# A change to a kernel

A Trainium2 kernel in raw Bass. Each change is traced through the code before it is run; then its result is given, and at the end why.

## The kernel

This version passes the check below. Parts that the changes do not touch are left out, as marked.

~~~python
from contextlib import ExitStack
import concourse.bass as bass
from concourse import mybir
ALU = mybir.AluOpType
ACT = mybir.ActivationFunctionType
AX = mybir.AxisListType
F32 = mybir.dt.float32
BF16 = mybir.dt.bfloat16
F32R = mybir.dt.float32r
I32 = mybir.dt.int32
U32 = mybir.dt.uint32
LN_EPS = 1e-5
# ... lines 13 to 20 left out
def fusion_program(nc, x, txt, ln1_g, ln1_b, w_patch, b_patch, ln2_g, ln2_b, cls_token, pos_emb,
                   w_attn, w_proj, gate_w, w1, b1, w2, b2, out):
    B, C, HH, _ = x.shape
    S, E = txt.shape[1:]
    PS = 16
    G = HH // PS
    T = 1 + G * G + S
# ... lines 28 to 30 left out
    EC = E // 128
    H, DK = 16, E // 16
    X, _, F = w1.shape
    FC = F // 128
    SLOT = 128
# ... lines 36 to 38 left out
    RES = E
    NOBODY = 1 << 20
    RING = 4
# ... lines 42 to 47 stand in the diff
    with ExitStack() as ctx:
        def sb(name, shape, dt=F32):
            return ctx.enter_context(nc.sbuf_tensor(name, shape, dt))
        def sem(name):
            return ctx.enter_context(nc.semaphore(name))
# ... lines 53 to 57 left out
        rows = rows_room[0:T, 0:B * E].rearrange("p (b n) -> p b n", b=B)
        w2_last = rows_room[:, 0:FC * E].rearrange("p (c d) -> p c d", c=FC)
        def carver(room):
            taken = [0]
            def carve(width):
                taken[0] += width
                assert taken[0] <= room.shape[1]
                return room[:, taken[0] - width:taken[0]]
            return carve
        carve = carver(experts[:, 3:X, :].rearrange("p e n -> p (e n)"))
        px = carve(C * PS * HH).rearrange("p (c n) -> p c n", c=C)[0:R]
        pxn = carve(2 * PD).rearrange("p (s n) -> p s n", s=2)[0:R]
        w_patch_sb = carve(PC * E).rearrange("p (c e) -> p c e", c=PC)
# ... lines 71 to 78 stand in the diff
        pxT = carve(2 * PC * R).rearrange("p (s c r) -> p s c r", s=2, c=PC)
        pz = carve(2 * E).rearrange("p (s n) -> p s n", s=2)[0:R]
        b_patch_sb = carve(E)[0:1]
        ones_row = carve(R)[0:1]
        ln2_g_bc = carve(E)[0:R]
        ln2_b_bc = carve(E)[0:R]
        pos_bc = carve(G * E).rearrange("p (w n) -> p w n", w=G)[0:R]
        cls_pos = carve(2 * E).rearrange("p (s n) -> p s n", s=2)[0:1]
# ... lines 87 to 94 stand in the diff
        carve = carver(work[:, :])
        in_slot = carve(B * SLOT // 2).bitcast(BF16).rearrange("p (b s) -> p b s", b=B)[0:T]
        tagged = carve(B * (2 + PIECES) * NBLK // 2).bitcast(BF16)\
            .rearrange("p (b f k) -> p b f k", b=B, f=2 + PIECES)[0:T]
        carve = carver(work[:, :])
# ... lines 100 to 102 left out
        blk_in = carve(RING * 2 * E).rearrange("p (s n) -> p s n", s=RING)
        act_up = sb("act_up", [128, FC, SLOT], F32R)
# ... lines 105 to 114 stand in the diff
        b2_bc = attn_w[:, 0:X * E].rearrange("p (x e) -> p x e", x=X)
        gate_sb = sb("gate_sb", [128, EC, X])
        b1T = sb("b1T", [128, X * FC])
        ident = sb("ident", [128, 128])
        ident_bf = sb("ident_bf", [T, T], BF16)
        mask_bf = sb("mask_bf", [T, HG, T], BF16)
# ... lines 121 to 126 stand in the diff
        px_six = sb("px_six", [R, G, C, 6])
        pz_six = sb("pz_six", [R, G, 6])
# ... lines 129 to 133 left out
        six2 = sb("six2", [T, 2, 6])
        mv1 = sb("mv1", [T, B, 2])
# ... lines 136 to 143 stand in the diff
        lsum = sb("lsum", [T, B])
        lkey = sb("lkey", [T, B, X])
        lfirst = sb("lfirst", [T, B])
        chosen = sb("chosen", [T, B, X])
# ... lines 148 to 175 left out
        bank = [ctx.enter_context(nc.psum_tensor(f"bank{i}", [128, 512], F32)) for i in range(8)]
# ... lines 177 to 187 left out
        st_x2 = [sem("st_x2_0"), sem("st_x2_1")]
        ld_blk = [sem(f"ld_blk{s}") for s in range(RING)]
        ld_b2 = sem("ld_b2")
        st_out = [sem("st_out0"), sem("st_out1")]
# ... lines 192 to 198 stand in the diff
        px_T = sem("px_T")
        px_Tcopied = sem("px_Tcopied")
# ... lines 201 to 203 left out
        pz_normed = sem("pz_normed")
# ... lines 205 to 216 left out
        xn_scaled = sem("xn_scaled")
        xn_ready = sem("xn_ready")
# ... lines 219 to 228 stand in the diff
        max_done = sem("max_done")
        shifted = sem("shifted")
        exp_done = sem("exp_done")
        pT_ps = sem("pT_ps")
        pT_copied = sem("pT_copied")
# ... lines 234 to 241 stand in the diff
        ln2_stats = sem("ln2_stats")
        ln2_pool = sem("ln2_pool")
        ln2_rstd = sem("ln2_rstd")
        x2n_ready = sem("x2n_ready")
        x2T_ps = sem("x2T_ps")
        x2T_copied = sem("x2T_copied")
        logit_ps = sem("logit_ps")
        logit_kept = sem("logit_kept")
# ... lines 250 to 276 left out
        LN1_EARLY, PEELED = 2, 4
        later = -(-(B - 2 * LN1_EARLY) // PEELED)
        LN1_GROUPS = [range(2 * n, 2 * n + 2) for n in range(LN1_EARLY)] + \
            [range(n, min(n + later, B)) for n in range(2 * LN1_EARLY, B, later)]
        PATCH_LOADS = 16 * (3 * (PC // C) + 1)
        def attention_steps(eng, step):
            for s in range(PEELED):
                step(s, s % 2)
# ... lines 285 to 296 stand in the diff
                                     tags[:, :, first:last].unsqueeze(3).to_broadcast(shape), ALU.mult)
        def proj_scale(eng, w):
            z = pz[:, w % 2, :]
            eng.wait_ge(pz_normed, w + 1)
            eng.tensor_tensor(z, z, ln2_g_bc, ALU.mult).then_inc(pz_scaled, 1)
            eng.wait_ge(pz_scaled, w + 1)
# ... lines 303 to 314 stand in the diff
        @block.sync
        def _(sp):
# ... lines 317 to 329 left out
            sp.dma_start(gate_sb[:, :, :], gate_w.rearrange("(k p) x -> p k x", p=128)).then_inc(ld_const, 16)
            sp.dma_start(b1_nat[:, :], b1.rearrange("x (c p) -> (x c) p", p=128)).then_inc(ld_const, 16)
            sp.dma_start(rows[T - S:T, :, :], txt.rearrange("b s e -> s b e")).then_inc(ld_txt, 16)
            sp.wait_ge(cls_done, 1)
            sp.dma_start(rows[0:1, :, :], cls_pos[:, 0:1, :].to_broadcast([1, B, E])).then_inc(ld_txt, 16)
# ... lines 335 to 362 left out
        def _(pool):
# ... lines 364 to 398 left out
            pool.iota(tags[:, :, 1], pattern=[[0, B]], base=0, channel_multiplier=1,
                      allow_small_or_imprecise_dtypes=True).then_inc(pool_const, 1)
            def rstd(mv, rs, chain, base):
                n, m, _ = mv.shape
                pool.tensor_tensor(rs[:, :, 1], mv[:, :, 1], eps[0:n, 0:m], ALU.add).then_inc(chain, 1)
                pool.wait_ge(chain, base + 1)
                pool.tensor_tensor(rs[:, :, 0], rs[:, :, 1], minus_half[0:n, 0:m], ALU.pow).then_inc(chain, 1)
                pool.wait_ge(chain, base + 2)
                return pool.tensor_tensor(rs[:, :, 1], mv[:, :, 0], rs[:, :, 0], ALU.mult)
            def patch_rstd(w):
                pool.wait_ge(px_stats, w + 1)
                rstd(pmv[:, w:w + 1, :], prs[:, w:w + 1, :], px_pool, 2 * w).then_inc(px_rstd, 1)
            patch_rstd(0)
            patch_rstd(1)
            for w in range(G + 2):
                if w >= 2:
                    pool.wait_ge(pz_stats, w - 1)
                    rstd(zmv[:, w - 2:w - 1, :], zrs[:, w - 2:w - 1, :], pz_pool, 2 * (w - 2)).then_inc(pz_rstd, 1)
# ... lines 417 to 424 left out
                if 2 <= w < G + 1:
                    proj_scale(pool, w - 2)
# ... lines 427 to 433 stand in the diff
                rstd(mv1[:, g, :], rs1[:, g, :], ln1_pool, 3 * n).then_inc(ln1_pool, 1)
                pool.wait_ge(ln1_pool, 3 * n + 3)
            def normalise(n, par):
                pool.tensor_tensor(xn[:, par, :], rows[:, n, :],
                                   rs1[:, n, 0:1].to_broadcast([T, E]), ALU.mult).then_inc(xn_scaled, 1)
                pool.wait_ge(xn_scaled, n - 1)
                pool.tensor_tensor(xn[:, par, :], xn[:, par, :],
# ... lines 441 to 460 stand in the diff
                if k >= RING:
                    pool.wait_ge(blk_done, k - RING + 1)
# ... lines 463 to 474 left out
            for par in range(2):
                pool.wait_ge(st_x2[par], 8 * B)
# ... lines 477 to 487 left out
        def _(act):
# ... lines 489 to 498 left out
            act.wait_ge(pool_const, 3)
            act.activation(unused[:, :], eps[0:1, 0:1], ACT.Identity)
            act.wait_ge(ld_patch, PATCH_LOADS)
            def patch_evict(w, par):
# ... lines 503 to 505 left out
                for c in range(PC):
                    src = bank[2 * par + c // 3][:, (c % 3) * R:(c % 3 + 1) * R]
                    ins = act.activation(pxT[:, par, c, :], src, ACT.Identity,
                                         bias=pg[:, 1, c // 2, c % 2:c % 2 + 1],
                                         scale=pg[:, 0, c // 2, c % 2:c % 2 + 1])
                ins.then_inc(px_Tcopied, 1)
            loop_by(2, act, G, patch_evict)
            for n in range(3 * EC + EC):
# ... lines 514 to 516 left out
                act.activation(dst, bank[6][:, 0:EC * 128].rearrange("p (k n) -> p k n", k=EC),
                               ACT.Copy).then_inc(wT_copied, 1)
# ... lines 519 to 586 stand in the diff
                act.activation(lexp[:, part, :], lexp[:, part, :], ACT.Exp).then_inc(l_exp, 1)
            act.activation(unused[:, :], ones_f[0:1, 0:1], ACT.Gelu)
# ... lines 589 to 616 left out
        def _(pe):
# ... lines 618 to 626 left out
            def patch_mm(w, par):
                pe.wait_ge(px_Tcopied, w + 1)
                if not early(w, 2):
                    pe.wait_ge(pz_normed, w - 1)
# ... lines 631 to 653 left out
                ins.then_inc(wT_ps, 1)
            pe.wait_ge(wT_copied, 4 * EC)
# ... lines 656 to 816 stand in the diff
            pe.matmul(bank[4][0:T, last], before[:, :], picks[:, last], start=False, stop=True)
            pe.matmul(bank[5][0:T, last], ones_bf[:, :], picks[:, last], start=False, stop=True).then_inc(rank_ps, 1)
# ... lines 819 to 885 left out
        def _(dve):
            patches = px.rearrange("r c (p w q) -> r c w p q", p=PS, w=G)
            def patch_stats(w):
# ... lines 889 to 894 left out
                dve.bn_aggr(pmv[:, w, :], px_six[:, w, :, :]).then_inc(px_stats, 1)
            def patch_norm(w):
# ... lines 897 to 899 left out
                dve.tensor_scalar(pxn[:, w % 2, :].rearrange("r (c p q) -> r c p q", c=C, p=PS),
                                  patches[:, :, w], prs[:, w, 0:1], prs[:, w, 1:2],
                                  ALU.mult, ALU.subtract).then_inc(px_norm, 1)
            def proj_stats(w):
                dve.wait_ge(pz_ps, w + 1)
                dve.bn_stats(pz_six[:, w, :], bank[4 + w % 2][0:R, 0:E]).then_inc(pz_chain, 1)
                dve.wait_ge(pz_chain, w + 1)
                dve.bn_aggr(zmv[:, w, :], pz_six[:, w, :]).then_inc(pz_stats, 1)
            def proj_norm(w):
                dve.wait_ge(pz_rstd, w + 1)
                if w >= 2:
# ... lines 911 to 916 stand in the diff
                if w < G:
# ... lines 918 to 931 left out
            dve.wait_ge(ld_tok, 16 * G)
            def ln1_statistics(n):
                entries = LN1_GROUPS[n]
                for b in entries:
                    ins = dve.bn_stats(six1[:, b, :], rows[:, b, :])
                ins.then_inc(ln1_chain, 1)
                dve.wait_ge(ln1_chain, n + 1)
                for b in entries:
                    ins = dve.bn_aggr(mv1[:, b, :], six1[:, b, :])
                ins.then_inc(ln1_stats, 1)
# ... lines 942 to 944 left out
            for b in LN1_GROUPS[0]:
                dve.tensor_scalar(xn[:, b, :], rows[:, b, :], rs1[:, b, 0:1], rs1[:, b, 1:2],
                                  ALU.mult, ALU.subtract).then_inc(xn_ready, 1)
            steps = [0]
            def then(*results):
                for ins in results:
# ... lines 951 to 963 stand in the diff
                then(dve.tensor_reduce(lfirst[:, first:last], key, AX.X, ALU.min))
                then(dve.tensor_tensor(pick, key, lfirst[:, first:last].unsqueeze(2).to_broadcast([T, n, X]),
                                       ALU.is_equal))
                if first:
# ... lines 968 to 1028 stand in the diff
                    subtract_largest(1)
# ... lines 1030 to 1054 stand in the diff
            dve.wait_ge(rank_ps, 1)
# ... lines 1056 to 1146 left out
            first = {}
# ... lines 1148 to 1164 left out
            last = {}
# ... lines 1166 to 1176 left out
def kernel(**inputs):
# ... lines 1178 to 1190 left out
    shape = (images, tokens, inputs["txt"].shape[2])
# ... lines 1192 to 1195 left out
~~~

## The check

Each version is built for the chip and then run in the instruction-level simulator with its race detector on. The run must end, and the outputs must be finite and agree with the reference within bounds. A version can fail by a data race, a semaphore race, a deadlock, NaN or inf, wrong values, a read of memory that it has not written, or a refusal by the build. The simulator fills memory that was never written with NaN and refuses most reads of bytes that still belong to an earlier tile. The race detector takes semaphore waits and drains, with what follows from them, as order. Queue order serves between TensorE's matmuls and transposes, except in the row-tile case below; on another engine it does not order a compute instruction's write after an earlier compute instruction's read, whatever the distance. It also counts as data races, when nothing orders them, two engines on one PSUM bank and 32-partition quadrant, reads included; two matmuls from different row tiles of one tiling mode into one bank and quadrant; and two Pool instructions in which different Q7 cores both read or both write the same 16 partitions, the cores being counted from each operand's start partition. A wait on an engine's compute instruction covers its earlier compute instructions. Most reads of SBUF or PSUM bytes last written under another tensor's name are refused, padding included.

## Change 1, to the kernel above

~~~diff
--- before.py
+++ after.py
@@ -42,6 +42,7 @@
     PIECES = 3
     HG = 4
     NG = H // HG
+    PAIRS = 4
     token_rows = nc.dram_tensor("token_rows", [B * T, 2 * E], F32)
     patch_rows = nc.dram_tensor("patch_rows", [G, R, E], F32)
     out_rows = out.rearrange("b t d -> (b t) d")
@@ -71,8 +72,8 @@
         w_nat = carve(4 * EC * E).rearrange("p (n e) -> p n e", n=4 * EC)
         b1_nat = carve(128)[0:X * FC]
         carve = carver(w1_ring[:, :, :].rearrange("p s n -> p (s n)"))
-        probs = carve(2 * H * T).rearrange("p (s h t) -> p s h t", s=2, h=H)[0:T]
-        probsT = carve(H * T).rearrange("p (h t) -> p h t", h=H)[0:T]
+        probs = carve(H * T).rearrange("p (j i t) -> p j i t", j=PAIRS, i=HG)[0:T]
+        probsT = carve(H * T).rearrange("p (j c v t) -> p j c v t", j=PAIRS, c=EC, v=2)[0:T]
         WORK = 5120
         work = sb("work", [128, WORK])
         carve = carver(work[:, :])
@@ -87,8 +88,10 @@
         carve = carver(work[:, :])
         xn = carve(2 * E).rearrange("p (s n) -> p s n", s=2)[0:T]
         xnT = carve(2 * EC * T).rearrange("p (s k t) -> p s k t", s=2, k=EC)
-        v_aug = carve(2 * H * (DK + 1)).rearrange("p (s h d) -> p s h d", s=2, h=H)[0:T]
-        o_sb = carve(E)[0:T]
+        v_pad = carve(2 * H * 2 * DK).rearrange("p (s g u d) -> p s g u d", s=2, g=H // 2, u=4)[0:T]
+        q_sb = carve(EC * T).rearrange("p (c t) -> p c t", c=EC)
+        k_pair = carve(2 * EC * T).rearrange("p (c v t) -> p c v t", c=EC, v=2)
+        rsum = carve(EC * T)
         oT = carve(EC * T).rearrange("p (k t) -> p k t", k=EC)
         x2 = carve(4 * E).rearrange("p (s n) -> p s n", s=2)[0:T]
         x2T = carve(EC * T).rearrange("p (k t) -> p k t", k=EC)
@@ -105,10 +108,6 @@
         act_low = sb("act_low", [128, FC, SLOT], F32R)
         w2_up = sb("w2_up", [128, FC, E], F32R)
         w2_low = sb("w2_low", [128, FC, E], F32R)
-        qk_up, qk_low = [v[:, :, :].rearrange("p c t -> p (c t)")[:, 0:2 * EC * T]
-                         .rearrange("p (n k t) -> p n k t", n=2, k=EC) for v in (act_up, act_low)]
-        heads_up, heads_low = [v[:, :, :].rearrange("p c e -> p (c e)")[:, 0:H * T]
-                               .rearrange("p (k h t) -> p k h t", k=EC, h=H // EC) for v in (w2_up, w2_low)]
         attn_w = sb("attn_w", [128, EC * 3 * E + EC * E])
         w_attnT = attn_w[:, 0:EC * 3 * E].rearrange("p (k n) -> p k n", k=EC)
         w_projT = attn_w[:, EC * 3 * E:].rearrange("p (k n) -> p k n", k=EC)
@@ -121,6 +120,8 @@
         before = sb("before", [T, T], BF16)
         ones_bf = sb("ones_bf", [T, T], BF16)
         head_of = sb("head_of", [128, H // EC])
+        in_pair = sb("in_pair", [128, 2])
+        ones_pair = sb("ones_pair", [T, 2, 2 * DK])
         minus_half = sb("minus_half", [128, B])
         eps = sb("eps", [128, B])
         pg = sb("pg", [128, 2, C, PC // C])
@@ -136,8 +137,7 @@
         rs1 = sb("rs1", [T, B, 2])
         mv2 = sb("mv2", [T, 2, 2])
         rs2 = sb("rs2", [T, 2, 2])
-        smax = sb("smax", [T, 2, H])
-        rsum = sb("rsum", [T, H])
+        smax = sb("smax", [T, PAIRS, HG])
         logits = sb("logits", [T, B, X])
         lmax = sb("lmax", [T, B])
         lexp = sb("lexp", [T, B, X])
@@ -192,7 +192,9 @@
         pool_const = sem("pool_const")
         pool_chain = sem("pool_chain")
         cls_done = sem("cls_done")
+        v_zero = sem("v_zero")
         v_ones = sem("v_ones")
+        pairs_known = sem("pairs_known")
         px_stats = sem("px_stats")
         px_rstd = sem("px_rstd")
         px_norm = sem("px_norm")
@@ -219,10 +221,8 @@
         xnT_ps = sem("xnT_ps")
         xnT_copied = sem("xnT_copied")
         qk_ps = sem("qk_ps")
-        qk_upper = sem("qk_upper")
-        qk_split = sem("qk_split")
-        heads_upper = sem("heads_upper")
-        heads_lower = sem("heads_lower")
+        q_copied = sem("q_copied")
+        k_copied = sem("k_copied")
         v_ps = sem("v_ps")
         v_copied = sem("v_copied")
         scores_ps = sem("scores_ps")
@@ -234,8 +234,6 @@
         pv_ps = sem("pv_ps")
         rsum_done = sem("rsum_done")
         o_done = sem("o_done")
-        oT_ps = sem("oT_ps")
-        oT_copied = sem("oT_copied")
         proj_ps = sem("proj_ps")
         resid_done = sem("resid_done")
         ln2_chain = sem("ln2_chain")
@@ -285,12 +283,8 @@
             with eng.Fori(2, B // 2 - 1) as i:
                 step(2 * i, 0)
                 step(2 * i + 1, 1)
-            for s in range(B - 2, B + 3):
+            for s in range(B - 2, B + 2):
                 step(s, s % 2)
-        def side_by_side(eng, heads, qk, c):
-            shape = [128, H // EC, T]
-            return eng.tensor_tensor(heads[:, c, :, :], qk[:, 1, c, :].bitcast(F32).unsqueeze(1).to_broadcast(shape),
-                                     head_of[:, :].unsqueeze(2).to_broadcast(shape), ALU.mult)
         def tag(eng, first, last):
             shape = [T, B, last - first, NBLK]
             return eng.tensor_tensor(tagged[:, :, first:last, :], in_blk[:, :, :].unsqueeze(2).to_broadcast(shape),
@@ -303,12 +297,6 @@
             eng.tensor_tensor(z, z, pos_bc[:, w, :], ALU.add).then_inc(pz_done, 1)
         def entry(n):
             return n if not isinstance(n, int) or 0 <= n < B else None
-        def probsT_bank(b, g):
-            return bank[2 + g] if closing(b) else bank[6 + g % 2]
-        def logit_bank(r):
-            return bank[7] if closing(r) else bank[1]
-        def closing(b):
-            return isinstance(b, int) and b >= B - 2
         def early(index, least):
             return isinstance(index, int) and index < least
         block = ctx.enter_context(nc.Block())
@@ -427,7 +415,12 @@
             for par in range(2):
                 pool.wait_ge(st_patch[par], 8 * G)
             pool.wait_ge(ld_txt, 32)
-            pool.memset(v_aug[:, :, :, :], 1.0).then_inc(v_ones, 1)
+            pool.memset(v_pad[:, :, :, :, :], 0.0).then_inc(v_zero, 1)
+            pool.memset(ones_pair[:, :, :], 0.0).then_inc(v_zero, 1)
+            pool.wait_ge(v_zero, 2)
+            for v in range(2):
+                ins = pool.memset(ones_pair[:, v, v * DK:(v + 1) * DK], 1.0)
+            ins.then_inc(v_ones, 1)
             def ln1_rstd(n):
                 g = slice(LN1_GROUPS[n].start, LN1_GROUPS[n].stop)
                 pool.wait_ge(ln1_stats, n + 1)
@@ -441,20 +434,17 @@
                                    rs1[:, n, 1:2].to_broadcast([T, E]), ALU.subtract).then_inc(xn_ready, 1)
             for n in range(LN1_EARLY):
                 ln1_rstd(n)
+            pool.wait_ge(xn_ready, LN1_EARLY)
             def attention(s, par):
-                ahead, f, r = entry(s + 2), entry(s), entry(s - 3)
-                if r is not None:
-                    pool.wait_ge(ln2_stats, r + 1)
-                    rstd(mv2[:, 1 - par:2 - par, :], rs2[:, 1 - par:2 - par, :], ln2_pool, 2 * r).then_inc(ln2_rstd, 1)
-                if f is not None:
-                    pool.wait_ge(qk_split, f + 1)
-                    for c in range(EC):
-                        side_by_side(pool, heads_low, qk_low, c).then_inc(heads_lower, 1)
+                ahead, b = entry(s + 2), entry(s - 1)
                 if ahead is not None:
                     pool.wait_ge(xnT_ps, s + 1)
                     normalise(ahead, par)
                 if isinstance(s, int) and s + LN1_EARLY < len(LN1_GROUPS):
                     ln1_rstd(s + LN1_EARLY)
+                if b is not None:
+                    pool.wait_ge(ln2_stats, b + 1)
+                    rstd(mv2[:, 1 - par:2 - par, :], rs2[:, 1 - par:2 - par, :], ln2_pool, 2 * b).then_inc(ln2_rstd, 1)
             attention_steps(pool, attention)
             last_row = pool.to_reg(B * T - 1)
             def load_block(k):
@@ -519,68 +509,77 @@
             act.wait_ge(wT_ps, 4 * EC + 1)
             act.activation(b1T[:, :], bank[6][:, 0:X * FC], ACT.Copy).then_inc(wT_copied, 1)
             act.wait_ge(v_ones, 1)
+            act.wait_ge(pairs_known, 1)
+            A, V, OX = bank[0], bank[1], bank[7]
             def copy_xnT(n, par):
                 act.wait_ge(xnT_ps, n + 1)
                 if not early(n, 2):
                     act.wait_ge(v_ps, n - 1)
-                act.activation(xnT[:, par, :, :], bank[7][:, 0:EC * T].rearrange("p (k t) -> p k t", k=EC),
+                act.activation(xnT[:, par, :, :], OX[:, 0:EC * T].rearrange("p (k t) -> p k t", k=EC),
                                ACT.Copy).then_inc(xnT_copied, 1)
+            def copy_q(n):
+                act.wait_ge(qk_ps, n + 1)
+                if not early(n, 1):
+                    act.wait_ge(scores_ps, NG * n)
+                act.activation(q_sb, A[:, 0:EC * T].rearrange("p (c t) -> p c t", c=EC), ACT.Copy)\
+                   .then_inc(q_copied, 1)
+            def copy_k(n, v):
+                act.activation(k_pair[:, :, v, :], A[:, EC * T:2 * EC * T].rearrange("p (c t) -> p c t", c=EC),
+                               ACT.Identity, scale=in_pair[:, v:v + 1]).then_inc(k_copied, 1)
+            def copy_v(n, par):
+                act.wait_ge(v_ps, n + 1)
+                if not early(n, 2):
+                    act.wait_ge(pv_ps, n - 1)
+                act.activation(v_pad[:, par, :, 0:4:3, :],
+                               V[0:T, 0:E].rearrange("p (g v d) -> p g v d", g=H // 2, v=2), ACT.Copy)\
+                   .then_inc(v_copied, 1)
             copy_xnT(0, 0)
+            copy_q(0)
+            copy_k(0, 0)
+            copy_k(0, 1)
+            copy_v(0, 0)
+            copy_xnT(1, 1)
             def attention(s, par):
-                n, f, e, b, r = entry(s + 1), entry(s), entry(s - 1), entry(s - 2), entry(s - 3)
-                A, BB = bank[0], bank[1]
+                f, n, m, r = entry(s), entry(s + 1), entry(s + 2), entry(s - 2)
                 def copy_pT(g):
-                    act.wait_ge(pT_ps, NG * b + g + 1)
-                    if g == 0 and not early(b, 1):
-                        act.wait_ge(pv_ps, b)
-                    act.activation(probsT[:, HG * g:HG * (g + 1), :],
-                                   probsT_bank(b, g)[0:T, 0:HG * T].rearrange("p (h t) -> p h t", h=HG),
+                    act.wait_ge(pT_ps, NG * f + g + 1)
+                    if g == 0 and not early(f, 1):
+                        act.wait_ge(pv_ps, f)
+                    act.activation(probsT[:, g, :, :, :],
+                                   bank[2 + g][0:T, 0:HG * T].rearrange("p (c v t) -> p c v t", c=EC, v=2),
                                    ACT.Copy).then_inc(pT_copied, 1)
                 def exponentiate(g):
-                    act.wait_ge(shifted, NG * e + g + 1)
-                    p = probs[:, 1 - par, HG * g:HG * (g + 1), :]
-                    act.activation(p, p, ACT.Exp, scale=float(DK) ** -0.5).then_inc(exp_done, 1)
-                if b is not None:
-                    copy_pT(0)
-                    copy_pT(1)
-                if f is not None:
-                    act.wait_ge(qk_ps, f + 1)
-                    if not early(f, 1):
-                        act.wait_ge(scores_ps, NG * f)
-                    act.activation(qk_up, A[:, 0:2 * EC * T].rearrange("p (n k t) -> p n k t", n=2, k=EC),
-                                   ACT.Copy).then_inc(qk_upper, 1)
-                if b is not None:
-                    copy_pT(2)
-                    copy_pT(3)
-                ending = isinstance(e, int) and e == B - 1
-                if e is not None:
-                    for g in range(NG if ending else 2):
-                        exponentiate(g)
-                if n is not None:
-                    copy_xnT(n, 1 - par)
-                if f is not None:
-                    act.wait_ge(v_ps, f + 1)
-                    if not early(f, 2):
-                        act.wait_ge(pv_ps, f - 1)
-                    act.activation(v_aug[:, par, :, 0:DK],
-                                   BB[0:T, 0:E].rearrange("p (h d) -> p h d", h=H), ACT.Copy)\
-                       .then_inc(v_copied, 1)
+                    act.wait_ge(shifted, NG * f + g + 1)
+                    act.activation(probs[:, g, :, :], probs[:, g, :, :], ACT.Exp, scale=float(DK) ** -0.5)\
+                       .then_inc(exp_done, 1)
                 if r is not None:
                     act.wait_ge(x2T_ps, r + 1)
                     if not early(r, 1):
                         act.wait_ge(logit_ps, r)
                     act.activation(x2T[:, :, :], A[:, 0:EC * T].rearrange("p (k t) -> p k t", k=EC),
                                    ACT.Copy).then_inc(x2T_copied, 1)
-                if e is not None and not ending:
+                if f is not None:
+                    exponentiate(0)
+                if n is not None:
+                    copy_v(n, 1 - par)
+                if f is not None:
+                    exponentiate(1)
+                    copy_pT(0)
                     exponentiate(2)
-                if b is not None:
-                    act.wait_ge(oT_ps, b + 1)
-                    if not early(b, 1):
-                        act.wait_ge(proj_ps, b)
-                    act.activation(oT[:, :, :], BB[:, 0:EC * T].rearrange("p (k t) -> p k t", k=EC),
-                                   ACT.Copy).then_inc(oT_copied, 1)
-                if e is not None and not ending:
+                    copy_pT(1)
+                if n is not None:
+                    copy_q(n)
+                if f is not None:
                     exponentiate(3)
+                    copy_pT(2)
+                if n is not None:
+                    copy_k(n, 0)
+                if f is not None:
+                    copy_pT(3)
+                if m is not None:
+                    copy_xnT(m, par)
+                if n is not None:
+                    copy_k(n, 1)
             attention_steps(act, attention)
             for n, part in enumerate((slice(0, B - 1), slice(B - 1, B))):
                 act.wait_ge(l_shifted, n + 1)
@@ -656,161 +655,137 @@
             pe.wait_ge(ld_const, 32)
             pe.transpose(bank[6][:, 0:X * FC], b1_nat[:, :], ident[0:X * FC, 0:X * FC]).then_inc(wT_ps, 1)
             pe.wait_ge(wT_copied, 4 * EC + 1)
+            A, V, O, OX = bank[0], bank[1], bank[6], bank[7]
             def norm_T(n, par):
                 pe.wait_ge(xn_ready, n + 1)
                 for k in range(EC):
-                    ins = pe.transpose(bank[7][:, k * T:(k + 1) * T], xn[:, par, k * 128:(k + 1) * 128],
+                    ins = pe.transpose(OX[:, k * T:(k + 1) * T], xn[:, par, k * 128:(k + 1) * 128],
                                        ident[0:T, 0:T])
                 ins.then_inc(xnT_ps, 1)
-            norm_T(0, 0)
-            pe.wait_ge(px_Tcopied, G)
-            pe.wait_ge(pz_normed, G)
+            def project_qk(n, par):
+                pe.wait_ge(xnT_copied, n + 1)
+                for m in range(2 * EC):
+                    for k in range(EC):
+                        ins = pe.matmul(A[:, m * T:(m + 1) * T], w_attnT[:, k, m * 128:(m + 1) * 128],
+                                        xnT[:, par, k, :], start=(k == 0), stop=(k == EC - 1))
+                ins.then_inc(qk_ps, 1)
+            def project_v(n, par):
+                for k in range(EC):
+                    ins = pe.matmul(V[0:T, 0:E], xnT[:, par, k, :], w_attnT[:, k, 2 * E:3 * E],
+                                    start=(k == 0), stop=(k == EC - 1))
+                ins.then_inc(v_ps, 1)
+            def mask(g):
+                pe.matmul(bank[2 + g][0:T, 0:HG * T], ident_bf[:, :],
+                          mask_bf[:, :, :].rearrange("p h t -> p (h t)"), start=True, stop=False)
             picks = chosen_bf[:, :, :].rearrange("p b x -> p (b x)")
             def early_ranks():
                 pe.wait_ge(chosen_done, 1)
+                pe.wait_ge(pT_copied, NG * B)
                 pe.matmul(bank[4][0:T, 0:B * X], before[:, :], picks, start=True, stop=False)
                 for d in range(1, B):
                     pe.matmul(bank[4][0:T, d * X:B * X], ones_bf[:, :], picks[:, 0:(B - d) * X],
                               start=False, stop=False)
                 pe.matmul(bank[5][0:T, 0:B * X], ones_bf[:, :], picks, start=True, stop=False)\
                   .then_inc(early_ranks_ps, 1)
+            norm_T(0, 0)
+            pe.wait_ge(px_Tcopied, G)
+            pe.wait_ge(pz_normed, G)
+            project_qk(0, 0)
+            project_v(0, 0)
+            norm_T(1, 1)
+            for g in range(NG):
+                mask(g)
+            pe.wait_ge(v_ones, 1)
             def attention(s, par):
-                n, f, b, r = entry(s + 1), entry(s), entry(s - 2), entry(s - 3)
-                A, BB = bank[0], bank[1]
-                def probs_T(g, b=b, par=par):
-                    pe.wait_ge(exp_done, NG * b + g + 1)
-                    if closing(b):
-                        pe.wait_ge(shifted, NG * (B - 1) + g + 1)
-                    elif g >= 2:
-                        pe.wait_ge(pT_copied, NG * b + g - 1)
-                    elif g == 1 and f is not None:
-                        pe.wait_ge(xnT_copied, f + 1)
-                    elif g == 0 and not early(b, 1):
-                        pe.wait_ge(o_done, b)
-                    for j in range(HG):
-                        ins = pe.transpose(probsT_bank(b, g)[0:T, j * T:(j + 1) * T],
-                                           probs[:, par, HG * g + j, :], ident[0:T, 0:T])
+                f, n, m, b, r = entry(s), entry(s + 1), entry(s + 2), entry(s - 1), entry(s - 2)
+                def probs_T(g):
+                    pe.wait_ge(exp_done, NG * f + g + 1)
+                    for i in range(HG):
+                        ins = pe.transpose(bank[2 + g][0:T, i * T:(i + 1) * T], probs[:, g, i, :], ident[0:T, 0:T])
                     ins.then_inc(pT_ps, 1)
-                def weighted_v(g):
-                    if closing(b):
-                        pe.wait_ge(pT_copied, NG * b + g + 1)
-                    for h in range(HG * g, HG * (g + 1)):
-                        ins = pe.matmul(bank[6][0:T, h * (DK + 1):(h + 1) * (DK + 1)], probsT[:, h, :],
-                                        v_aug[:, par, h, :], start=True, stop=True)
-                    if g == NG - 1:
-                        ins.then_inc(pv_ps, 1)
-                def mask(g):
-                    if not early(f, 1):
-                        pe.wait_ge(shifted, NG * (f - 1) + g + 1)
-                    pe.matmul(bank[2 + g][0:T, 0:HG * T], ident_bf[:, :],
-                              mask_bf[:, :, :].rearrange("p h t -> p (h t)"), start=True, stop=False)
-                def scores(g):
-                    c, h = HG * g // (H // EC), HG * g % (H // EC)
-                    pe.wait_ge(heads_lower, EC * f + c + 1)
-                    out = bank[2 + g][0:T, 0:HG * T]
-                    for n, (q, k) in enumerate(((qk_up, heads_up), (qk_low, heads_up), (qk_up, heads_low))):
-                        ins = pe.matmul(out, q[:, 0, c, :], k[:, c, h:h + HG, :].rearrange("p h t -> p (h t)"),
-                                        start=False, stop=(n == 2))
-                    ins.then_inc(scores_ps, 1)
-                fills = isinstance(s, int) and s == B
-                filled_before = isinstance(s, int) and s == B + 1
-                if b is not None and not filled_before:
-                    probs_T(0)
-                    probs_T(1)
-                if f is not None:
-                    pe.wait_ge(xnT_copied, f + 1)
-                    if not early(f, 4):
-                        pe.wait_ge(x2T_copied, f - 3)
-                    elif f >= 1:
-                        pe.wait_ge(qk_split, f)
-                    for m in range(2 * EC):
-                        for k in range(EC):
-                            ins = pe.matmul(A[:, m * T:(m + 1) * T], w_attnT[:, k, m * 128:(m + 1) * 128],
-                                            xnT[:, par, k, :], start=(k == 0), stop=(k == EC - 1))
-                    ins.then_inc(qk_ps, 1)
-                if b is not None and not filled_before:
-                    probs_T(2)
-                    probs_T(3)
-                if f is not None:
-                    if not early(f, 3):
-                        pe.wait_ge(resid_done, f - 2)
-                    elif f >= 1:
-                        pe.wait_ge(v_copied, f)
-                    if not early(f, 4):
-                        pe.wait_ge(logit_kept, f - 3)
+                def next_mask(g):
+                    pe.wait_ge(pT_copied, NG * f + g + 1)
+                    mask(g)
+                if r is not None:
+                    if f is not None:
+                        pe.wait_ge(k_copied, 2 * f + 2)
+                    pe.wait_ge(x2n_ready, r + 1)
                     for k in range(EC):
-                        ins = pe.matmul(BB[0:T, 0:E], xnT[:, par, k, :], w_attnT[:, k, 2 * E:3 * E],
-                                        start=(k == 0), stop=(k == EC - 1))
-                    ins.then_inc(v_ps, 1)
-                    mask(0)
-                    mask(1)
-                if b is not None:
-                    if not closing(b):
-                        pe.wait_ge(pT_copied, NG * (b + 1))
-                    pe.wait_ge(v_copied, b + 1)
-                    weighted_v(0)
-                if f is not None:
-                    mask(2)
-                    mask(3)
-                if b is not None:
-                    weighted_v(1)
-                if n is not None:
-                    norm_T(n, 1 - par)
-                if b is not None:
-                    weighted_v(2)
-                if f is not None:
-                    pe.wait_ge(heads_upper, f + 1)
-                    scores(0)
-                if b is not None:
-                    weighted_v(3)
-                if f is not None:
-                    scores(1)
-                if r is not None:
-                    pe.wait_ge(x2n_ready, r + 1)
-                    if f is None:
-                        pe.wait_ge(x2T_copied, r)
-                    for k in range(EC):
-                        ins = pe.transpose(A[:, k * T:(k + 1) * T], x2[:, 1 - par, k * 128:(k + 1) * 128],
+                        ins = pe.transpose(A[:, k * T:(k + 1) * T], x2[:, par, k * 128:(k + 1) * 128],
                                            ident[0:T, 0:T])
                     ins.then_inc(x2T_ps, 1)
                 if f is not None:
-                    scores(2)
-                if fills:
-                    probs_T(0, b + 1, 1 - par)
-                    probs_T(1, b + 1, 1 - par)
+                    pe.wait_ge(q_copied, f + 1)
+                    pe.wait_ge(k_copied, 2 * f + 2)
+                    for c in range(EC):
+                        for j in range(PAIRS):
+                            rows_j = slice(32 * j, 32 * j + 32)
+                            ins = pe.matmul(bank[2 + j][0:T, c * 2 * T:(c + 1) * 2 * T], q_sb[rows_j, c, :],
+                                            k_pair[rows_j, c, :, :].rearrange("p v t -> p (v t)"),
+                                            start=False, stop=(c == EC - 1))
+                            if c == EC - 1:
+                                ins.then_inc(scores_ps, 1)
+                if r is not None:
+                    pe.wait_ge(x2T_copied, r + 1)
+                    if b is not None:
+                        pe.wait_ge(o_done, b + 1)
+                    for k in range(EC):
+                        ins = pe.matmul(O[0:T, 2 * EC * T:2 * EC * T + X], x2T[:, k, :], gate_sb[:, k, :],
+                                        start=(k == 0), stop=(k == EC - 1))
+                    ins.then_inc(logit_ps, 1)
+                if n is not None:
+                    project_qk(n, 1 - par)
+                    if r is not None:
+                        pe.wait_ge(resid_done, r + 1)
+                    if f is not None:
+                        pe.wait_ge(v_copied, f + 1)
+                    project_v(n, 1 - par)
+                if f is not None:
+                    probs_T(0)
                 if b is not None:
                     pe.wait_ge(o_done, b + 1)
-                    if f is not None:
-                        pe.wait_ge(v_copied, f + 1)
-                    else:
-                        pe.wait_ge(resid_done, b)
-                        pe.wait_ge(logit_kept, b - 1)
+                    if n is not None:
+                        pe.wait_ge(v_copied, n + 1)
+                    elif r is not None:
+                        pe.wait_ge(resid_done, r + 1)
                     for k in range(EC):
-                        ins = pe.transpose(BB[:, k * T:(k + 1) * T], o_sb[:, k * 128:(k + 1) * 128],
-                                           ident[0:T, 0:T])
-                    ins.then_inc(oT_ps, 1)
-                if f is not None:
-                    scores(3)
-                if fills:
-                    probs_T(2, b + 1, 1 - par)
-                    probs_T(3, b + 1, 1 - par)
-                if b is not None:
-                    pe.wait_ge(oT_copied, b + 1)
-                if r is not None:
-                    pe.wait_ge(x2T_copied, r + 1)
-                    if b is None:
-                        pe.wait_ge(logit_kept, r)
-                    for k in range(EC):
-                        ins = pe.matmul(logit_bank(r)[0:T, E:E + X], x2T[:, k, :], gate_sb[:, k, :],
-                                        start=(k == 0), stop=(k == EC - 1))
-                    ins.then_inc(logit_ps, 1)
-                if b is not None:
-                    for k in range(EC):
-                        ins = pe.matmul(BB[0:T, 0:E], oT[:, k, :], w_projT[:, k, :],
+                        ins = pe.matmul(V[0:T, E:2 * E], oT[:, k, :], w_projT[:, k, :],
                                         start=(k == 0), stop=(k == EC - 1))
                     ins.then_inc(proj_ps, 1)
-                    if isinstance(b, int) and b == B - 1:
-                        early_ranks()
+                if f is not None:
+                    probs_T(1)
+                if m is not None:
+                    pe.wait_ge(xnT_copied, s + 2)
+                    norm_T(m, par)
+                if f is not None:
+                    probs_T(2)
+                    probs_T(3)
+                    if n is not None:
+                        for g in range(NG - 1):
+                            next_mask(g)
+                    pe.wait_ge(pT_copied, NG * (f + 1))
+                    if b is not None:
+                        pe.wait_ge(o_done, b + 1)
+                    if r is not None:
+                        pe.wait_ge(logit_kept, r + 1)
+                    pe.wait_ge(v_copied, f + 1)
+                    for c in range(EC):
+                        for v in range(2):
+                            for j in range(PAIRS):
+                                out = O[32 * j:32 * j + 32, c * T:(c + 1) * T]
+                                pe.matmul(out, v_pad[:, par, PAIRS * c + j, 2 * v:2 * v + 2, :]
+                                          .rearrange("p u d -> p (u d)"), probsT[:, j, c, v, :],
+                                          start=(c == 0 and v == 0), stop=(v == 1), skip_group_check=True)
+                    for v in range(2):
+                        for j in range(PAIRS):
+                            out = O[32 * j:32 * j + 32, EC * T:2 * EC * T]
+                            ins = pe.matmul(out, ones_pair[:, v, :], probsT[:, j, :, v, :],
+                                            start=False, stop=(v == 1), skip_group_check=True)
+                    ins.then_inc(pv_ps, 1)
+                    if n is not None:
+                        next_mask(NG - 1)
+                if b is not None and f is None:
+                    early_ranks()
             attention_steps(pe, attention)
             pe.wait_ge(chosen_done, 2)
             last = slice((B - 1) * X, B * X)
@@ -911,6 +886,9 @@
                     dve.wait_ge(st_patch[w % 2], 16 * (w // 2))
                 dve.tensor_scalar(pz[:, w % 2, :], bank[4 + w % 2][0:R, 0:E], zrs[:, w, 0:1], zrs[:, w, 1:2],
                                   ALU.mult, ALU.subtract).then_inc(pz_normed, 1)
+            dve.wait_ge(pool_const, 8)
+            dve.tensor_reduce(in_pair[:, :], head_of[:, :].rearrange("p (j v) -> p v j", v=2), AX.X, ALU.add)\
+               .then_inc(pairs_known, 1)
             patch_stats(0)
             patch_stats(1)
             for w in range(G + 2):
@@ -951,13 +929,16 @@
                     ins.then_inc(r_chain, 1)
                 steps[0] += len(results)
                 dve.wait_ge(r_chain, steps[0])
-            def choose(first, last):
+            def shift_logits(first, last):
                 n = last - first
                 over_x = lmax[:, first:last].unsqueeze(2).to_broadcast([T, n, X])
-                lg, key, pick = logits[:, first:last, :], lkey[:, first:last, :], chosen[:, first:last, :]
+                lg, key = logits[:, first:last, :], lkey[:, first:last, :]
                 then(dve.tensor_reduce(lmax[:, first:last], lg, AX.X, ALU.max))
                 dve.tensor_tensor(lexp[:, first:last, :], lg, over_x, ALU.subtract).then_inc(l_shifted, 1)
                 then(dve.tensor_tensor(key, lg, over_x, ALU.is_equal))
+            def choose(first, last):
+                n = last - first
+                key, pick = lkey[:, first:last, :], chosen[:, first:last, :]
                 then(dve.scalar_tensor_tensor(out=key, in0=key, scalar=float(-X),
                                               in1=expert_no[:, :].unsqueeze(1).to_broadcast([T, n, X]),
                                               op0=ALU.mult, op1=ALU.add))
@@ -968,61 +949,40 @@
                     dve.wait_ge(early_ranks_ps, 1)
                 dve.tensor_copy(chosen_bf[:, first:last, :], pick).then_inc(chosen_done, 1)
             dve.wait_ge(pool_const, 14)
+            A, V, O, OX = bank[0], bank[1], bank[6], bank[7]
             def attention(s, par):
-                f, b, r = entry(s), entry(s - 2), entry(s - 3)
-                A, BB = bank[0], bank[1]
-                if f is not None:
-                    dve.wait_ge(qk_upper, f + 1)
-                    if not early(f, 1):
-                        dve.wait_ge(scores_ps, NG * f)
-                    dve.tensor_tensor(qk_low, A[:, 0:2 * EC * T].rearrange("p (n k t) -> p n k t", n=2, k=EC),
-                                      qk_up.bitcast(F32), ALU.subtract).then_inc(qk_split, 1)
-                    for c in range(EC):
-                        ins = side_by_side(dve, heads_up, qk_up, c)
-                    ins.then_inc(heads_upper, 1)
-                if r is not None:
-                    dve.wait_ge(ln2_rstd, r + 1)
-                    if not early(r, 2):
-                        dve.wait_ge(x2T_ps, r - 1)
-                    dve.tensor_scalar(x2[:, 1 - par, 0:E], x2[:, 1 - par, RES:RES + E], rs2[:, 1 - par, 0:1],
-                                      rs2[:, 1 - par, 1:2], ALU.mult, ALU.subtract).then_inc(x2n_ready, 1)
-                early_choice = isinstance(r, int) and r == B - 2
+                f, b, r = entry(s), entry(s - 1), entry(s - 2)
+                ending = isinstance(s, int) and s == B
                 def keep_logits():
                     dve.wait_ge(logit_ps, r + 1)
-                    dve.tensor_copy(logits[:, r, :], logit_bank(r)[0:T, E:E + X]).then_inc(logit_kept, 1)
+                    dve.tensor_copy(logits[:, r, :], O[0:T, 2 * EC * T:2 * EC * T + X]).then_inc(logit_kept, 1)
                 def largest(g):
                     dve.wait_ge(scores_ps, NG * f + g + 1)
-                    dve.tensor_reduce(smax[:, par, HG * g:HG * (g + 1)],
-                                      bank[2 + g][0:T, 0:HG * T].rearrange("p (h t) -> p h t", h=HG),
+                    dve.tensor_reduce(smax[:, g, :], bank[2 + g][0:T, 0:HG * T].rearrange("p (h t) -> p h t", h=HG),
                                       AX.X, ALU.max).then_inc(max_done, 1)
                 def subtract_largest(g):
-                    heads = slice(HG * g, HG * (g + 1))
                     dve.wait_ge(max_done, NG * f + g + 1)
-                    if g == 0 and not early(f, 2):
-                        dve.wait_ge(pT_ps, NG * (f - 1))
-                    dve.tensor_tensor(probs[:, par, heads, :],
+                    if g == 0 and not early(f, 1):
+                        dve.wait_ge(pT_ps, NG * f)
+                    dve.tensor_tensor(probs[:, g, :, :],
                                       bank[2 + g][0:T, 0:HG * T].rearrange("p (h t) -> p h t", h=HG),
-                                      smax[:, par, heads].unsqueeze(2).to_broadcast([T, HG, T]),
+                                      smax[:, g, :].unsqueeze(2).to_broadcast([T, HG, T]),
                                       ALU.subtract).then_inc(shifted, 1)
-                if isinstance(s, int) and s + LN1_EARLY < len(LN1_GROUPS):
-                    ln1_statistics(s + LN1_EARLY)
+                if b is not None:
+                    dve.wait_ge(pv_ps, b + 1)
+                    dve.reciprocal(rsum, O[:, EC * T:2 * EC * T]).then_inc(rsum_done, 1)
+                    dve.wait_ge(rsum_done, b + 1)
+                    if not early(b, 1):
+                        dve.wait_ge(proj_ps, b)
+                    dve.tensor_tensor(oT.rearrange("p k t -> p (k t)"), O[:, 0:EC * T], rsum, ALU.mult)\
+                       .then_inc(o_done, 1)
+                if r is not None and f is None:
+                    keep_logits()
+                if ending:
+                    dve.wait_ge(logit_kept, B - 1)
+                    shift_logits(0, B - 1)
                 if f is not None:
                     largest(0)
-                if b is not None:
-                    ov = bank[6][0:T, 0:H * (DK + 1)].rearrange("p (h d) -> p h d", h=H)
-                    dve.wait_ge(pv_ps, b + 1)
-                    dve.reciprocal(rsum[:, :], ov[:, :, DK]).then_inc(rsum_done, 1)
-                    dve.wait_ge(rsum_done, b + 1)
-                    if not early(b, 1):
-                        dve.wait_ge(oT_ps, b)
-                    dve.tensor_tensor(o_sb.rearrange("p (h d) -> p h d", h=H), ov[:, :, 0:DK],
-                                      rsum[:, :].unsqueeze(2).to_broadcast([T, H, DK]), ALU.mult)\
-                       .then_inc(o_done, 1)
-                if early_choice:
-                    keep_logits()
-                    dve.wait_ge(logit_kept, B - 1)
-                    choose(0, B - 1)
-                if f is not None:
                     largest(1)
                     subtract_largest(0)
                     largest(2)
@@ -1030,25 +990,36 @@
                     largest(3)
                     subtract_largest(2)
                     subtract_largest(3)
+                if isinstance(s, int) and s + LN1_EARLY < len(LN1_GROUPS):
+                    ln1_statistics(s + LN1_EARLY)
                 if b is not None:
-                    res = x2[:, par, RES:RES + E]
+                    res = x2[:, 1 - par, RES:RES + E]
                     dve.wait_ge(proj_ps, b + 1)
                     if not early(b, 2):
-                        dve.wait_ge(st_x2[par], 8 * (b - par))
-                    dve.tensor_tensor(res, BB[0:T, 0:E], rows[:, b, :], ALU.add).then_inc(resid_done, 1)
+                        dve.wait_ge(st_x2[1 - par], 8 * (b - (1 - par)))
+                    dve.tensor_tensor(res, V[0:T, E:2 * E], rows[:, b, :], ALU.add).then_inc(resid_done, 1)
                     dve.wait_ge(resid_done, b + 1)
-                    dve.bn_stats(six2[:, par, :], res).then_inc(ln2_chain, 1)
+                    dve.bn_stats(six2[:, 1 - par, :], res).then_inc(ln2_chain, 1)
                     dve.wait_ge(ln2_chain, b + 1)
-                if r is not None and not early_choice:
+                if r is not None and f is not None:
                     keep_logits()
                 if b is not None:
-                    dve.bn_aggr(mv2[:, par, :], six2[:, par, :]).then_inc(ln2_stats, 1)
+                    dve.bn_aggr(mv2[:, 1 - par, :], six2[:, 1 - par, :]).then_inc(ln2_stats, 1)
+                if ending:
+                    choose(0, B - 1)
+                if b is not None:
+                    dve.wait_ge(ln2_rstd, b + 1)
+                    if not early(b, 2):
+                        dve.wait_ge(x2T_ps, b - 1)
+                    dve.tensor_scalar(x2[:, 1 - par, 0:E], x2[:, 1 - par, RES:RES + E], rs2[:, 1 - par, 0:1],
+                                      rs2[:, 1 - par, 1:2], ALU.mult, ALU.subtract).then_inc(x2n_ready, 1)
             attention_steps(dve, attention)
             def weight_piece(n):
                 return dve.tensor_copy(tags[:, :, 2 + n], weight[:, :])
             def rest_of_weight(n):
                 return dve.tensor_tensor(weight[:, :], weight[:, :], tags[:, :, 2 + n], ALU.subtract)
             dve.wait_ge(logit_kept, B)
+            shift_logits(B - 1, B)
             choose(B - 1, B)
             dve.wait_ge(l_exp, 2)
             then(dve.tensor_reduce(lsum[:, :], lexp[:, :, :], AX.X, ALU.add))
~~~

### Trace

1. The diff in order.
 - PAIRS = 4 is added. In w1_ring, `probs` becomes a single buffer [T, j, i, t] and `probsT` becomes (j, c, v, t).
 - In work, `v_pad`, `q_sb`, `k_pair` and `rsum` replace `v_aug` and `o_sb`. The qk/heads views of act and w2 go.
 - `in_pair` and `ones_pair` are new tensors; `smax` is reduced to one copy.
 - Semaphores `v_zero`, `pairs_known`, `q_copied`, `k_copied` are added; `qk_upper`, `qk_split`, `heads_*` and `oT_*` go.
 - `attention_steps` ends at B+1.
 - Pool zeroes `v_pad`, builds `ones_pair`, adds a wait on `xn_ready`, and runs rstd for s-1.
 - ACT, PE and DVE attention are rewritten over banks 0 (A), 1 (V), 2-5, 6 (O) and 7 (OX).
 - `choose` is split into `shift_logits` and `choose`.

2. Shapes. The output slice `O[32 * j:32 * j + 32...]` takes 2·DK partitions, so DK = 16, E = 256, EC = 2. Pair g = 4c+j holds heads 2g and 2g+1. `v_pad` needs 2·16·2·16 = 1024 = 2·8·4·16. `v_pad[:, par, :, 0:4:3, :]` fills u = 0 and u = 3. Reading `2v:2v+2` gives [V0, 0] or [0, V1]. Output partition 32j+16v+d in chunk c is feature 128c+32j+16v+d, which is what `w_projT` expects. Work takes 2560+16T words, within 5120 up to T = 160. Bank O needs 4T+X ≤ 512 columns; T is in left-out input lines, though 4T ≤ 512 was already needed.

3. `in_pair`. `head_of` viewed as "p v j" and summed over j gives the parity of p//16. `copy_k` scales K per partition by it, so each T-column half of a 32-row score matmul isolates one head. Does `dve.wait_ge(pool_const, 8)` cover `head_of`? The Pool constant lines are left out, so the printed lines do not decide it. ACT's use is guarded by `pairs_known`.

4. `v_pad` initialisation. Pool waits for `st_patch` and `ld_txt`, zeroes both buffers, waits `v_zero` 2, then writes the two disjoint ones ranges. ACT waits `v_ones` before `copy_v`, and PE waits it before using `ones_pair`. Every `v_pad` byte is written. For the patch-phase data that `q_sb` overlays, the patch stores were finished before `v_ones`; PE's patch reads precede `qk_ps`. That overlay is ordered.

5. Scores. Mask runs with start=True over 4T columns of bank 2+g. Scores for row tile j write only bank 2+j, with start=False, so the bits set by mask make them accumulate. Do two row tiles meet in one bank? Tile j is 32 rows and stays in its own bank. Mask has K = T, a different tiling mode if T > 32; T is not printed, but 1+G·G+S at that size is unlikely to be smaller. Stop is given only on the c = 1 columns; the rank matmuls of the passing kernel also stop on a subset of their bank's opened columns without `skip_group_check`.

6. pv flags. For each j, c = 0, v = 0 carries start and clears the bits of bank 6 in quadrant j. By the Trainium skill's PSUM page the clearing is per bank × quadrant, so four column tiles do not disturb each other. c = 0, v = 1 adds; c = 1, v = 0 finds clear bits and overwrites; the row sums at 2T:4T behave likewise. The logits group at 4T is complete and `logit_kept` r+1 is waited before pv. The sums fill all 128 partitions, so `reciprocal` reads written data.

7. Bank A. At step s = 5: x2T(3) waits `k_copied` 12, so A of entry 5 is consumed; `project_qk(6)` follows `x2T_copied` 4. At s = 0, the scores' waits `q_copied` 1 and `k_copied` 2 protect `project_qk(1)`. At s = B and B+1 the earlier copies have been waited. A stays exclusive.

8. Bank V. `project_v(6)` waits `resid_done` 4 and `v_copied` 6; proj(4) then waits `v_copied` 7. DVE reads V[E:2E] after `proj_ps`, and the next `project_v` waits that read. At s = B, `resid_done` B-1 replaces `v_copied`. No two engines meet.

9. Bank O at the logits. Logit(r) waits `o_done` b+1, after both DVE reads. At s = B+1 that wait is absent, but the `chosen_done` wait of `early_ranks` at s = B follows the previous logit copy on DVE. Banks 4 and 5 are held until `pT_copied` 4B.

10. Single buffers and write-after-read. `subtract_largest(0)` waits `pT_ps` 4f before rewriting `probs`. `smax[:, g]` is rewritten after `scores_ps`, whose matmuls follow `next_mask(g)`, which waits `pT_copied`, hence exp, hence shifted. `rsum` is rewritten after `pv_ps` b+1, and pv(b) waited `o_done` b. `oT` waits `proj_ps` b. `q_sb` and `k_pair` wait `scores_ps` 4n. `probsT` waits `pv_ps` f. Each has a semaphore path even on one engine.

11. Layer norm 2. Parity of b = s-1 is 1-par and of r = s-2 is par, as indexed. `rs2` is rewritten after `ln2_stats` b+1, an aggregate that follows DVE's older read. `six2` reuse is ordered through the previous `ln2_rstd`. x2's low half waits `x2T_ps` b-1; its residual half waits `st_x2` 8·(b-(1-par)), e.g. b = 4 waits 32, two stores. The storing lines on sync are left out.

12. xn. Pool waits `xn_ready` 2 before adding its own increments, so DVE's two come first. `normalise(2)` waits `xnT_ps` 1, so slot 0 has been read. `norm_T(m)` waits `xnT_copied` s+2 before reusing OX.

13. Deadlock. In step s, PE goes x2T, scores, logit, project, probs_T(0), proj, probs_T(1), norm_T, probs_T(2,3), masks 0 to 2, pv, mask 3. ACT goes x2T, exp0, copy_v, exp1, pT0, exp2, pT1, copy_q, exp3, pT2, copy_k, pT3, copy_xnT, copy_k. Proj needs copy_v, which needs only exp0 and `project_v`. DVE emits `o_done` first, then the shifts, then waits proj; pv's `logit_kept` comes after that proj. Pool's rstd(b) needs DVE's same-step aggregate, and the `ln1_rstd` before it needs statistics that DVE issues earlier. At s = B, `choose` comes after proj, which PE issues before `early_ranks`. No cycle.

14. Choice split. `shift_logits(0, B-1)` waits `logit_kept` B-1; `key` is joined by `then`; `l_shifted` still counts two. `lexp` is not touched by `choose`.

15. Operands. ACT and DVE read PSUM and write SBUF, and no Pool operand is in PSUM. The moving operand `probsT[:, j, :, v, :]` is [T, 2, T] against a flat [32, 2T] output: the counts agree, and the Trainium skill does not say whether the builder wants equal ranks.

16. Forecast. No certain fault is found. Remaining doubts are the count 8 on `pool_const` and unseen sync lines. The riskiest new access is the shared bank 6, closed by `pe.wait_ge(logit_kept, r + 1)` and `pe.wait_ge(o_done, b + 1)`. A pass is expected.

Verdict before the run: it passes the check (chance of passing: 71 in 100).

### Result

The version passed the check. It also gave the right result on a Trainium2 chip.

## Why change 1 passed

A near version failed with a semaphore race:

~~~text
SemaphoreRace: PE (I-1951) waits for semaphore $161 xn_ready >= 2, which can be met by DVE (I-3458) (incremented it to 2) and also by Pool (I-628) (incremented it to 3): on hardware the wait may pass after either.
~~~

From that version to this one:

~~~diff
--- before.py
+++ after.py
@@ -435,4 +435,5 @@
             for n in range(LN1_EARLY):
                 ln1_rstd(n)
+            pool.wait_ge(xn_ready, LN1_EARLY)
             def attention(s, par):
                 ahead, b = entry(s + 2), entry(s - 1)
@@ -727,7 +728,8 @@
                 if r is not None:
                     pe.wait_ge(x2T_copied, r + 1)
-                    pe.wait_ge(xnT_copied, s + 2 if n is not None else B)
+                    if b is not None:
+                        pe.wait_ge(o_done, b + 1)
                     for k in range(EC):
-                        ins = pe.matmul(OX[0:T, E:E + X], x2T[:, k, :], gate_sb[:, k, :],
+                        ins = pe.matmul(O[0:T, 2 * EC * T:2 * EC * T + X], x2T[:, k, :], gate_sb[:, k, :],
                                         start=(k == 0), stop=(k == EC - 1))
                     ins.then_inc(logit_ps, 1)
@@ -754,6 +756,4 @@
                     probs_T(1)
                 if m is not None:
-                    if r is not None:
-                        pe.wait_ge(logit_kept, r + 1)
                     pe.wait_ge(xnT_copied, s + 2)
                     norm_T(m, par)
@@ -767,4 +767,6 @@
                     if b is not None:
                         pe.wait_ge(o_done, b + 1)
+                    if r is not None:
+                        pe.wait_ge(logit_kept, r + 1)
                     pe.wait_ge(v_copied, f + 1)
                     for c in range(EC):
@@ -954,5 +956,5 @@
                 def keep_logits():
                     dve.wait_ge(logit_ps, r + 1)
-                    dve.tensor_copy(logits[:, r, :], OX[0:T, E:E + X]).then_inc(logit_kept, 1)
+                    dve.tensor_copy(logits[:, r, :], O[0:T, 2 * EC * T:2 * EC * T + X]).then_inc(logit_kept, 1)
                 def largest(g):
                     dve.wait_ge(scores_ps, NG * f + g + 1)
@@ -975,5 +977,5 @@
                     dve.tensor_tensor(oT.rearrange("p k t -> p (k t)"), O[:, 0:EC * T], rsum, ALU.mult)\
                        .then_inc(o_done, 1)
-                if r is not None:
+                if r is not None and f is None:
                     keep_logits()
                 if ending:
@@ -1000,4 +1002,7 @@
                     dve.bn_stats(six2[:, 1 - par, :], res).then_inc(ln2_chain, 1)
                     dve.wait_ge(ln2_chain, b + 1)
+                if r is not None and f is not None:
+                    keep_logits()
+                if b is not None:
                     dve.bn_aggr(mv2[:, 1 - par, :], six2[:, 1 - par, :]).then_inc(ln2_stats, 1)
                 if ending:
~~~

The weakest place is `xn_ready`, which two engines increment: DVE for entries 0 and 1, then Pool in `normalise` from entry 2. PE's `norm_T(1, 1)` waits for 2.

Pool's first `normalise(2)` is gated by `xnT_ps` 1. That needs only `norm_T(0, 0)`, hence only DVE's first increment. Without a further wait, Pool could add its increment before DVE's second. The value 2 would then not prove that entry 1 is in `xn`, and PE could transpose unwritten rows.

The near version's message names this pair: PE waits for `xn_ready >= 2`, met by DVE (to 2) and also by Pool (to 3). The added `pool.wait_ge(xn_ready, LN1_EARLY)`, with `LN1_EARLY` = 2, holds Pool until both DVE increments are in, so Pool can only make 3 and above.

The kernel before the change had the same two incrementers. There Pool waited `qk_split` 1 before its first `normalise`. DVE raises that after its two `xn_ready` increments, and a wait on an engine's compute instruction covers its earlier compute instructions. The change deletes that wait with the head splitting. The deciding rule, that two engines' increments that nothing orders may not both be able to meet one wait, comes from the check and the message.

The trace in hindsight. The forecast was right. Step 12 decided it: "Pool waits `xn_ready` 2 before adding its own increments, so DVE's two come first". It did not notice that the deleted `qk_split` wait had done this before, and step 16 ranked bank 6 as riskiest instead.

Step 13 is false in "which needs only exp0 and `project_v`": from entry 2, `copy_v` also has `act.wait_ge(pv_ps, n - 1)`. That pv is issued one step earlier on PE, so no cycle follows.

Steps 3, 11 and 16 leaned on left-out lines (`pool_const`, the `st_x2` stores), and step 5 guessed that T exceeds 32. The pass settles for the check the `pool_const` count of 8 and step 15's operand ranks.

To carry over. When a change deletes a handshake between two engines that both increment one semaphore, check whether that handshake also ordered their increments, and find the line that now puts one engine's last increment, or the wait that counts it, before the other's first.
